# A change to a kernel

A Trainium2 kernel in raw Bass. Each change is traced through the code before it is run; then its result is given, and at the end why.

## The inputs

From the reference program:

~~~python
kernel_name = 'mk_macaron_d1_jaxref_r8_187b8b'
~~~

The reference program's inputs, by name, type and shape:

~~~text
L0_attn_x: float32 [4, 1024, 128]
L0_attn_Wq: float32 [128, 128]
L0_attn_Wk: float32 [128, 128]
L0_attn_Wv: float32 [128, 128]
L0_attn_Wo: float32 [128, 128]
L0_ffn_wqkv: float32 [2, 128, 1536]
L0_ffn_q_scale: float32 [2, 64]
L0_ffn_k_scale: float32 [2, 64]
L0_ffn_wo: float32 [2, 512, 128]
L0_ffn_ln_g: float32 [2, 128]
L0_ffn_ln_b: float32 [2, 128]
L0_ffn_w1: float32 [2, 128, 682]
L0_ffn_b1: float32 [2, 682]
L0_ffn_w2: float32 [2, 341, 128]
L0_ffn_b2: float32 [2, 128]
~~~

## The kernel

This version passes the check below. Parts that the changes do not touch are left out, as marked.

~~~python
from contextlib import ExitStack
import numpy as np
import concourse.bass as bass
from concourse import mybir
F32 = mybir.dt.float32
BF16 = mybir.dt.bfloat16
ALU = mybir.AluOpType
ACT = mybir.ActivationFunctionType
AX = mybir.AxisListType.X
P = 128
B, S = 4, 1024
NT = S // P
TOK = B * S
FH, FD = 8, 64
INNER = FH * FD
# ... lines 16 to 21 left out
CHN = [min(P, HID - P * j) for j in range(CH)]
GH, GD = 16, 8
LN_EPS = 1e-5
BLOCKS = 8
CW = TOK // BLOCKS
# ... lines 27 to 39 left out
class Count:
    def __init__(self, sem, per, by=1, first=1):
        self.sem, self.per, self.by, self.first = sem, per, by, first
    def at(self, layer, n, c):
        return (layer * NT + n) * (self.per * self.by) + (self.first + c * self.by)
def need(eng, count, layer, n, c):
    v = count.at(layer, n, c)
    if not isinstance(v, int) or v > count.first:
        eng.wait_ge(count.sem, v)
def program(nc, x, wqkv, qkscale, wo, w1, w2, cols, rope_cos, rope_sin, bandmask, identb_d, identf_d,
            gw, g_cos, g_sin, causal, stack_ones, out):
    ctx = ExitStack()
    with ctx:
        def sb(name, shape, dt=F32):
            return ctx.enter_context(nc.sbuf_tensor(name, shape, dt))
        def sem(name):
            return ctx.enter_context(nc.semaphore(name))
# ... lines 57 to 62 left out
        ones = sb("ones", [P, P])
# ... lines 64 to 66 left out
        eps = sb("eps", [P, 1])
# ... lines 68 to 80 left out
        qkn = sb("qkn", [P, 2, 2 * INNER])
        t1 = sb("t1", [P, 2, 2 * INNER])
        t2 = sb("t2", [P, 2, 2 * INNER])
# ... lines 84 to 92 left out
        h1 = sb("h1", [P, CW])
        hc = sb("hc", [P, CW])
        hq = sb("hq", [P, CW])
        rstd = sb("rstd", [P, CW])
        hn = sb("hn", [P, CW])
        gel = sb("gel", [P, CH, CW])
        act_t = sb("act_t", [P, CH, CW])
        ps = [ctx.enter_context(nc.psum_tensor(f"ps{i}", [P, 2, 512], F32)) for i in range(2)]
        psr = ctx.enter_context(nc.psum_tensor("psr", [P, 4, 512], F32))
        ps_qk, ps_s = ps
# ... lines 103 to 109 left out
        qst = [slots(t) for t in (prT[:].rearrange("p a u k -> p (a u k)"), qkn[:].rearrange("p a d -> p (a d)"),
# ... lines 111 to 113 left out
        parts = [t.bitcast(BF16)[:, 0:6 * CW].rearrange("p (a j t) -> p a j t", a=2, j=3)
                 for t in (qT[:].rearrange("p b j q -> p (b j q)"), oT[:].rearrange("p j b q -> p (j b q)"),
                           o_all[:, 0:3 * CW], o_all[:, 3 * CW:6 * CW])]
        resid = [t.rearrange("p (a t) -> p a t", a=2) for t in (sqk[:], o_all[:, 6 * CW:8 * CW])]
        y_flat, t1_flat, t2_flat = (t[:].rearrange("p a t -> p (a t)") for t in (y_in, t1, t2))
        def pT(kt, heads, lo, hi):
            n, c = S - kt * P, heads[0]
            if kt == 6:
                buf, at = y_flat, 3 * S
            elif kt == 7:
                buf, at = t2_flat, 3 * 512
            elif kt % 2 == 0:
                buf, at = y_flat, 0
            else:
                buf, at, c = (t1_flat, t2_flat)[c // 2], 0, c % 2
            return buf[:, at + c * n:at + (c + len(heads)) * n].rearrange("p (c n) -> p c n", n=n)[:, :, lo:hi]
        acc = ps_s
# ... lines 131 to 195 left out
        n_mean = sem("n_mean")
        n_cen = sem("n_cen")
        n_sq = sem("n_sq")
        n_var = sem("n_var")
        n_log = sem("n_log")
        n_rstd = sem("n_rstd")
        n_out = sem("n_out")
# ... lines 203 to 253 left out
        def steps(eng, step, layer0):
            for lay in range(layer0, layer0 + DEPTH):
                for n in range(2):
                    step((layer0, lay, n))
                with eng.Fori(2, NT - 1) as n:
# ... lines 259 to 270 left out
        def halves(m):
            return ((slice(0, 64), bass.ds(m * P, P)), (slice(64, P), bass.ds(m * P + 1, P)))
        def chunks(t):
            return t[:].rearrange("p a (c t) -> p (a c) t", t=CW)
# ... lines 275 to 307 left out
        def order(i):
# ... lines 309 to 311 left out
            for s, stream in enumerate(streams):
                at = 0.0
                for n, (cost, names) in enumerate(stream):
                    placed.append((at / whole[s] if whole[s] else n / 100, s, n, names))
                    at += cost
# ... lines 317 to 324 left out
        def max_slot(name):
            return psr[:, 2 * (RING1.index(name) % 2):2 * (RING1.index(name) % 2) + 2, :]
        def exp_slot(name):
            slot = SLOT2[RING2.index(name)]
            return ps_qk[:, slot, :] if slot < 2 else psr[:, slot - 2, :]
# ... lines 330 to 333 left out
        def max_slot_free(eng, name):
            at = RING1.index(name)
            if at >= 2:
                kind, g, *k = RING1[at - 2]
# ... lines 338 to 341 left out
        def exp_slot_free(eng, name):
            at = RING2.index(name)
            if SLOT2[at] >= 2 and GONE2[at] is None:
                eng.wait_ge(nT_sb, GROUPS)
            if GONE2[at] is not None:
                kind, g, k = RING2[GONE2[at]]
# ... lines 348 to 351 left out
        JOBS = [("v", 0), ("o2", 0), ("qkt", 0), ("qkt", 1), ("g", 0), ("g", 1), ("pt", 0), ("pt", 1), ("g", 2),
                ("v", 1), ("o2", 1), ("qkt", 2), ("qkt", 3), ("a", 0), ("a", 1), ("pt", 2), ("pt", 3), ("a", 2),
                ("v", 2), ("o2", 2), ("qkt", 4), ("qkt", 5), ("w2", 0), ("pt", 4), ("pt", 5), ("wo", 0),
                ("v", 3), ("o2", 3), ("qkt", 6), ("qkt", 7), ("mean", 0), ("pt", 6), ("pt", 7), ("var", 0), None, None]
        BANKS = 4
        FREED = {"qkt": qkt_sb, "pt": pt_sb, "o2": o2_sb, "g": gelu_done, "a": glu_done, "w2": yo_done, "wo": y1_done,
                 "mean": hc_done, "var": lnv_done}
        SLOT_LAG = {"qkt": (2, 1), "pt": (2, 2), "o2": (1, 3)}
        STEP_LAG = {"v": 0, "g": 2, "a": 2, "w2": 2, "wo": 1, "mean": 1, "var": 1}
        def bank(kind, number):
            return psr[:, JOBS.index((kind, number)) % BANKS, :]
        def bank_free(eng, cur, kind, number):
            at = JOBS.index((kind, number))
            for places in range(BANKS, 3 * len(JOBS), BANKS):
                gone, j = divmod(len(JOBS) - 1 - at + places, len(JOBS))
# ... lines 367 to 370 left out
                if kind_j in SLOT_LAG:
# ... lines 372 to 374 left out
                    done = per * ((slot - lag) % B) + half + 1
                else:
                    tile = back(cur, gone + STEP_LAG[kind_j])
                    done = number_j + 1
                if tile is not None:
                    if kind_j == "v":
                        need(eng, v_sb[number_j], *tile, 1)
                    else:
                        need(eng, FREED[kind_j], *tile, done)
# ... lines 384 to 386 left out
        def _(sp):
# ... lines 388 to 393 left out
            with sp.Fori(0, NT // 2) as i:
                for u in range(2):
                    sp.wait_ge(xt_ps, 2 * i + u + 1)
                    sp.dma_start(prT[:, u, 0:B, :], x[:, bass.ds((2 * i + u) * P, P), :].rearrange("b p d -> p b d")).then_inc(x_in[u], 16)
# ... lines 398 to 445 left out
            def store_parts(n):
# ... lines 447 to 450 left out
                heads, at = slice(b * GH, (b + 1) * GH), slice(u * CW, (u + 1) * CW)
                sp.dma_start(scratch_q[heads, :, :, at], parts[n % 4][:, 0, :, :]).then_inc(gparts_out[n % 4], 16)
                for j in range(3):
                    sp.dma_start(scratch_k[heads, j, :, at], parts[n % 4][:, 1, j, :]).then_inc(gparts_out[n % 4], 16)
            def load_ones(d):
                sp.dma_start(kst[d][9 * GD:9 * GD + 3, :, :],
                             stack_ones.unsqueeze(1).broadcast_to([3, GROUP, S])).then_inc(tail_in[d], 16)
            def load_stacks(g):
                if g >= DEEP:
                    sp.wait_ge(p2_ps, exp_count(g - DEEP, len(EXP_JOBS) - 1))
                for c in range(GROUP):
                    head = g * GROUP + c
                    q = scratch_q[head:head + 1, :, :, :].rearrange("o d j t -> (o d j) t").unsqueeze(0)
                    sp.dma_start(qst[g % DEEP][0:9 * GD, c, :], q.broadcast_to([3, 3 * GD, S])).then_inc(st_in[g % DEEP][c], 16)
                    k = scratch_k[head:head + 1, :, :, :].rearrange("o j d t -> (o j d) t").unsqueeze(1)
                    sp.dma_start(kst[g % DEEP][0:9 * GD, c, :], k.broadcast_to([3 * GD, 3, S])).then_inc(st_in[g % DEEP][c], 16)
            def store_max(g):
                sp.wait_ge(nT_sb, g + 1)
                for c in range(GROUP):
                    sp.dma_start(qst[g % DEEP][9 * GD:9 * GD + 3, c, :], nT[3 * NT * c:3 * NT * (c + 1), g % 2, :]).then_inc(nT_in[g % 2], 16)
            for b in range(B):
                need(sp, v_lo[b], DEPTH, 0, 1)
                need(sp, v_hi[b], DEPTH, 0, 0)
            for n in range(2 * B):
                store_parts(n)
                if n in (1, 3):
                    for k in (n - 1, n):
                        sp.wait_ge(gparts_out[k], 64)
                    load_ones(n // 2)
                    load_stacks(n // 2)
            for k in range(4):
                sp.wait_ge(gparts_out[k], 128)
            load_ones(2)
            load_stacks(2)
            store_max(0)
            for i in range(GROUPS):
                if 1 <= i < GROUPS - 2:
                    load_stacks(i + 2)
                if i + 1 < GROUPS:
                    store_max(i + 1)
            load_attention(DEPTH)
            load_wo(DEPTH)
            load_mlp(DEPTH)
            steps(sp, step, DEPTH)
            with sp.Fori(0, NT // 2) as i:
                for u in range(2):
                    sp.wait_ge(o_sb, 2 * i + u + 3)
                    sp.dma_start(out[:, bass.ds((2 * i + u) * P, P), :].rearrange("b p d -> p b d"), pr[:, u, 0:B, :]).then_inc(o_out[u], 16)
            for u in range(2):
                sp.wait_ge(o_out[u], 16 * (NT // 2 + 1))
        @block.tensor
        def _(pe):
            for c in credits["tensor"]:
                pe.sem_inc(c.sem, 1)
            pe.wait_ge(const_in, 96)
            pe.wait_ge(memsets, N_MEMSET)
            with pe.Fori(0, NT // 2) as i:
                for u in range(2):
                    pe.wait_ge(x_in[u], 16 * i + 16)
                    pe.wait_ge(xt_sb, 2 * i + u + 1)
                    for b in range(B):
# ... lines 512 to 525 stand in the diff
                def project_v(s):
                    bank_free(pe, cur, "v", s)
                    pe.matmul(bank("v", s), hs[:, s, :], wqkv_s[:, 2 * INNER:], start=True, stop=True).then_inc(v_ps.sem, 1)
                def project_qk(s):
                    if s == 0:
                        if isinstance(tile0[1], int) and tile0[1] == 0:
                            pe.wait_ge(wqkv_in, 16 * (tile0[0] + 1))
                        need(pe, hs_ready, *tile0, 1)
                    need(pe, qkn_done, *tile0, s)
                    for j in range(2):
                        last = pe.matmul(ps_qk[:, j, :], hs[:, s, :], wqkv_s[:, j * INNER:(j + 1) * INNER],
                                         start=True, stop=True)
                    last.then_inc(qk_ps.sem, 1)
                def turn_qk(s):
                    tile, b = item(cur, s, 1)
                    if tile is None:
                        return
                    for j in range(2):
                        need(pe, (rot_done, rotk_done)[j], *tile, b + 1)
                        bank_free(pe, cur, "qkt", 2 * s + j)
                        for i in range(PAIRS):
                            last = pe.transpose(bank("qkt", 2 * s + j)[:, i * P:(i + 1) * P],
                                                t1[:, b % 2, j * INNER + i * P:j * INNER + (i + 1) * P], identf[:])
                        last.then_inc(qkt_ps.sem, 1)
                def scores(s):
                    tile, b = item(cur, s, 1)
                    if tile is None:
                        return
                    need(pe, exp_done, *tile, b)
                    for i in range(2):
                        if i == 1:
                            need(pe, qkt_sb, *tile, 2 * b + 2)
                        pe.matmul(ps_s[:, i, :], identb[:], mask[:, bass.ds(tile[1], 1), :].broadcast_to([P, PAIRS, P]),
                                  start=True, stop=False, skip_group_check=True)
                    for j in range(PAIRS):
                        for w in range(2):
                            for i in range(2):
                                last = pe.matmul(ps_s[w * 64:(w + 1) * 64, i, j * P:(j + 1) * P],
                                                 qT[i * 64:(i + 1) * 64, b, j, w * 64:(w + 1) * 64],
                                                 kT[i * 64:(i + 1) * 64, b, j, w * WIN:w * WIN + P],
                                                 start=False, stop=(j == PAIRS - 1), skip_group_check=True)
                    last.then_inc(s_ps.sem, 1)
                def turn_probs(s):
                    tile, b = item(cur, s, 2)
                    if tile is None:
                        return
                    for h in range(2):
                        need(pe, p_norm, *tile, 2 * b + h + 1)
                        bank_free(pe, cur, "pt", 2 * s + h)
                        for i in range(4):
                            last = pe.transpose(bank("pt", 2 * s + h)[:, i * P:(i + 1) * P], pr[:, b % 2, 4 * h + i, :],
                                                identf[:])
                        last.then_inc(pt_ps.sem, 1)
                def weigh_values(s):
                    tile, b = item(cur, s, 3)
                    if tile is None:
                        return
                    need(pe, v_lo[b], *tile, 1)
                    need(pe, v_hi[b], *tile, 1)
                    bank_free(pe, cur, "o2", s)
# ... lines 586 to 626 left out
                def mean():
                    if tile1 is None:
                        return
                    need(pe, y1_done, *tile1, 1)
                    bank_free(pe, cur, "mean", 0)
                    pe.matmul(bank("mean", 0), ones[:], y_att[:, :, bass.ds(tile1[1] * P, P)], start=True, stop=True).then_inc(mean_ps.sem, 1)
                def variance():
                    if tile1 is None:
                        return
                    need(pe, hq_done, *tile1, 1)
                    bank_free(pe, cur, "var", 0)
                    pe.matmul(bank("var", 0), ones[:], hq[:], start=True, stop=True).then_inc(var_ps.sem, 1)
                for s in range(B):
# ... lines 640 to 651 left out
                    if s == 3:
                        mean()
# ... lines 654 to 663 left out
                    if s == 3:
                        variance()
# ... lines 666 to 671 left out
            pe.wait_ge(n_out, 1 + 2 * BLOCKS)
            for n in range(2 * B):
                z = y_in[:, n // 2, 1 + n % 2 * CW:1 + (n % 2 + 1) * CW]
                upto(pe, grot, 2 * n - 1)
                for j in range(2):
                    last = pe.matmul(ps_qk[:, j, :], gw_s[:, j, :], z, start=True, stop=True)
                last.then_inc(gqk_ps, 1)
                upto(pe, grot, 2 * n)
                for j in range(2):
                    last = pe.matmul(ps_s[:, j, :], gw_s[:, 2 + j, :], z, start=True, stop=True)
                last.then_inc(gqk_ps, 1)
                upto(pe, gv_sb, n - 1)
                for i in range(4):
                    last = pe.matmul(psr[:, n % 2, i * P:(i + 1) * P], z[:, i * P:(i + 1) * P], gw_s[:, 4, :],
# ... lines 686 to 717 left out
                for n, c in enumerate(heads):
                    own = where[:, n * (hi - lo):(n + 1) * (hi - lo)]
                    last = pe.matmul(own, kst[g % DEEP][0:9 * GD + 3, c, kt * P:(kt + 1) * P],
                                     qst[g % DEEP][0:9 * GD + 3, c, kt * P + lo:kt * P + hi], start=True, stop=lo > 0)
                    if lo == 0:
                        last = pe.matmul(own[:, 0:P], identb[:], causal_s[:, 1, :], start=False, stop=True)
                last.then_inc(p2_ps, 1)
            def products(g, kt, half):
                if kt == 0 and half == 0:
                    pe.wait_ge(vh_done, g + 1)
                    pe.wait_ge(zero_done, 1)
                if kt == 0:
                    upto(pe, acc_done, 2 * (g - 1) + half + 1)
                pe.wait_ge(p2_exp, exp_count(g, FIRST[kt + 1] - 1))
                lo = max(kt * P, half * 512)
                for c in range(GROUP):
                    last = pe.matmul(acc[32 * c:32 * c + VW, half, lo - half * 512:512], vh[:, g % 2, c, kt, :],
                                     pT(kt, (c,), lo - kt * P, (half + 1) * 512 - kt * P), start=(kt == 0),
                                     stop=(kt == 4 * half + 3), skip_group_check=True)
                last.then_inc(pv_ps if half else pv_lo, 1)
            def turn_products(g, half):
                exp_slot_free(pe, ("fin", g, half))
                pe.wait_ge(acc_done, 2 * g + half + 1)
                for t in range(4):
                    last = pe.transpose(exp_slot(("fin", g, half))[:, t * P:(t + 1) * P],
                                        acc_sb[:, half * 512 + t * P:half * 512 + (t + 1) * P], identf[:])
                last.then_inc(fin_ps, 1)
            for kind, g, *k in SCHEDULE:
                if kind == "max":
                    max_job(g, *k)
                if kind == "nT":
                    turn_maxima(g)
                if kind == "exp":
                    exp_job(g, *k)
                if kind == "pv":
                    products(g, *k)
                if kind == "fin":
                    turn_products(g, *k)
            with pe.Fori(0, NT // 2) as i:
                for u in range(2):
                    pe.wait_ge(w_stage, 2 * i + u + 1)
                    pe.wait_ge(w_tsb, 2 * i + u + 1)
                    for b in range(B):
                        last = pe.transpose(ps_qk[:, u, b * P:(b + 1) * P], t1[:, u, b * P:(b + 1) * P], identf[:])
                    last.then_inc(w_tps, 1)
                    pe.wait_ge(w_tsb, 2 * i + u + 3)
                    pe.wait_ge(w_done, 2 * i + u + 1)
                    pe.matmul(ps_s[:, u, :], gw_s[:, 5, :], t2[:, u, 0:CW], start=True, stop=True).then_inc(w_ps, 1)
            pe.wait_ge(w_done, NT + 2)
            norm(2, xf)
            steps(pe, step, DEPTH)
            with pe.Fori(0, NT // 2) as i:
                for u in range(2):
                    pe.wait_ge(o_stage, 2 * i + u + 1)
                    pe.wait_ge(o_sb, 2 * i + u + 1)
                    for b in range(B):
                        last = pe.transpose(ps_qk[:, u, b * P:(b + 1) * P], prT[:, u, b, :], identf[:])
                    last.then_inc(o_ps, 1)
        @block.vector
# ... lines 777 to 783 stand in the diff
            dve.memset(ones[:], 1.0 / P).then_inc(memsets, 1)
            dve.memset(eps[:], LN_EPS).then_inc(memsets, 1)
            dve.memset(tiny[:], 1e-37).then_inc(memsets, 1)
            for y in (y_in, y_att, y_mid):
                dve.memset(y[:, :, 0:1], 0.0).then_inc(memsets, 1)
            dve.memset(w2_s[:, 2, :], 0.0).then_inc(memsets, 1)
            dve.memset(hs[:], 0.0).then_inc(memsets, 1)
# ... lines 791 to 811 stand in the diff
                need(dve, qk_ps, lay, n, 0)
                if isinstance(n, int):
                    if lay % DEPTH:
                        need(dve, yo_done, lay - 1, n, 2)
                    else:
                        dve.wait_ge(n_out, 1 + BLOCKS * (2 * (lay // DEPTH) + 1))
                dve.tensor_copy(hs[:], y[:, :, bass.ds(n * P, P)]).then_inc(hs_ready.sem, 1)
            def step(cur):
                ahead, tile0, tile1, tile2 = (back(cur, d) for d in range(-1, 3))
                def sum_exponentials(s):
                    tile, b = item(cur, s, 2)
                    if tile is None:
                        return
                    need(dve, exp_done, *tile, b + 1)
                    dve.tensor_reduce(psum_e[:, b % 2, 0, :], pr[:, b % 2, :, :], axis=AX, op=ALU.add).then_inc(esum_done.sem, 1)
                def reciprocals(s):
                    tile, b = item(cur, s, 2)
                    if tile is None:
                        return
                    need(dve, esum_done, *tile, b + 1)
                    need(dve, p_norm, *tile, 2 * (b - 1))
                    dve.reciprocal(psum_e[:, b % 2, 1, :], psum_e[:, b % 2, 0, :]).then_inc(rsum_done.sem, 1)
                def keep_values(s):
                    if tile0 is None:
                        return
                    need(dve, v_ps, *tile0, s + 1)
                    need(dve, v_lo[s], *tile0, 1)
                    dve.tensor_copy(vown[:, s, :], bank("v", s)).then_inc(v_sb[s].sem, 1)
                def squares(s):
                    need(dve, sq_done, *tile0, s + 1)
                    dve.tensor_reduce(ss[:], sqk[:].rearrange("p (h d) -> p h d", d=FD), axis=AX,
                                      op=ALU.add).then_inc(ss_red.sem, 1)
                def normalise(s):
                    u = s % 2
                    need(dve, rn_done, *tile0, s + 1)
                    need(dve, t2_done, *tile0, 2 * s - 2)
                    need(dve, t1_done, *tile0, s - 1)
                    dve.scalar_tensor_tensor(out=qkn[:, u, :].rearrange("p (h d) -> p h d", d=FD),
                                             in0=rn[:].unsqueeze(2).broadcast_to([P, 2 * FH, FD]), scalar=1e12,
                                             in1=ps_qk[:].rearrange("p a (h d) -> p (a h) d", d=FD),
                                             op0=ALU.min, op1=ALU.mult).then_inc(qkn_done.sem, 1)
                def rope_cosines(s):
                    u = s % 2
                    need(dve, qkn_done, *tile0, s + 1)
                    need(dve, tab_scaled, *tile0, 2)
                    need(dve, qkt_ps, *tile0, 2 * (s - 2) + 2)
                    dve.tensor_tensor(t1[:, u, :].rearrange("p (a h d) -> p a h d", a=2, d=FD),
                                      qkn[:, u, :].rearrange("p (a h d) -> p a h d", a=2, d=FD),
                                      rope_n[:, 0, :, :].unsqueeze(2).broadcast_to([P, 2, FH, FD]),
                                      ALU.mult).then_inc(t1_done.sem, 1)
                def rope_sum(s):
                    u = s % 2
                    need(dve, t2_done, *tile0, 2 * s + 2)
                    need(dve, t1_done, *tile0, s + 1)
                    dve.tensor_tensor(t1[:, u, 0:INNER], t1[:, u, 0:INNER], t2[:, u, 0:INNER], ALU.add).then_inc(rot_done.sem, 1)
                def maxima(s):
                    tile, b = item(cur, s, 1)
                    if tile is None:
                        return
                    need(dve, s_ps, *tile, b + 1)
                    need(dve, exp_done, *tile, b - 1)
                    dve.tensor_reduce(nmax[:, b % 2, :], ps_s[:].rearrange("p a (u k) -> p (a u) k", k=P), axis=AX,
                                      op=ALU.max, negate=True).then_inc(max_done.sem, 1)
                def gated(j):
# ... lines 876 to 879 left out
                    dve.scalar_tensor_tensor(out=act_t[0:CHN[j], j, :], in0=bank("a", j)[0:CHN[j], :],
                                             scalar=cols_s[0:CHN[j], j:j + 1], in1=gel[0:CHN[j], j, :],
                                             op0=ALU.add, op1=ALU.mult).then_inc(glu_done.sem, 1)
                def layer_out():
# ... lines 884 to 888 left out
                    if lay % DEPTH == 0:
                        for rows, at in halves(m):
                            last = dve.scalar_tensor_tensor(out=y_mid[rows, :, at], in0=pv[rows], scalar=cols_s[rows, 8:9],
                                                            in1=y_att[rows, :, at], op0=ALU.add, op1=ALU.add)
# ... lines 893 to 895 left out
                    for rows, at in halves(m):
                        last = dve.scalar_tensor_tensor(out=hv[rows], in0=pv[rows], scalar=cols_s[rows, 8:9],
                                                        in1=y_att[rows, :, at], op0=ALU.add, op1=ALU.add)
                    last.then_inc(yo_done.sem, 1)
                    need(dve, yo_done, lay, m, 1)
                    xv = xT[:, :, bass.ds(m * P, P)]
                    dve.scalar_tensor_tensor(out=xv, in0=hv, scalar=0.5, in1=xv, op0=ALU.mult,
                                             op1=ALU.add).then_inc(yo_done.sem, 1)
                def attention_out():
# ... lines 905 to 909 left out
                    for rows, at in halves(m):
                        last = dve.tensor_tensor(y_att[rows, :, at], bank("wo", 0)[rows].rearrange("p (b t) -> p b t", b=B),
                                                 y[rows, :, at], ALU.add)
                    last.then_inc(y1_done.sem, 1)
                def centre():
# ... lines 915 to 919 left out
                    dve.tensor_tensor(hc[:].rearrange("p (b t) -> p b t", b=B), y_att[:, :, bass.ds(tile1[1] * P, P)],
                                      bank("mean", 0).rearrange("p (b t) -> p b t", b=B), ALU.subtract).then_inc(hc_done.sem, 1)
                def layer_norm():
# ... lines 923 to 926 left out
                    dve.tensor_tensor(hc[:], hc[:], rstd[:], ALU.mult).then_inc(hn_done.sem, 1)
# ... lines 928 to 930 left out
                    dve.tensor_scalar(hn[:], hc[:], cols_s[:, 6:7], cols_s[:, 7:8], ALU.mult,
# ... lines 932 to 973 left out
            def rotated(n, dst, src, tab, part):
                dve.wait_ge(gqk_ps, 2 * n + part + 1)
                upto(dve, gp1, n - 1)
                dve.tensor_tensor(v3(dst, n % 2), src[:], tab[:, n % 2 * CW:(n % 2 + 1) * CW].unsqueeze(1).broadcast_to([P, 2, CW]),
                                  ALU.mult).then_inc(grot, 1)
            def keep_projected_values(n):
                b, u = divmod(n, 2)
                dve.wait_ge(gv_ps, n + 1)
                dve.tensor_scalar(
                    v_all[:, b * S:(b + 1) * S].rearrange("p (h t d) -> p t h d", h=GH, t=NT)[:, 4 * u:4 * u + 4, :, :],
                    psr[:, u, :].rearrange("p (t h d) -> p t h d", t=4, d=GD), 1.0, None, ALU.mult).then_inc(gv_sb, 1)
            for n in range(2 * B + 1):
                if n < 2 * B:
                    rotated(n, t1, ps_qk, gcos, 0)
                if n > 0:
                    dve.wait_ge(gp1, n)
                    upto(dve, gp2, n - 2)
                    dve.tensor_tensor(resid[(n - 1) % 2], v3(t1, (n - 1) % 2), parts[(n - 1) % 4][:, :, 0, :],
                                      ALU.subtract).then_inc(gr1, 1)
                if n < 2 * B:
                    rotated(n, t2, ps_s, gsin, 1)
                if n > 0:
                    dve.wait_ge(gp2, n)
                    dve.tensor_tensor(parts[(n - 1) % 4][:, :, 2, :], resid[(n - 1) % 2], parts[(n - 1) % 4][:, :, 1, :],
                                      ALU.subtract).then_inc(gp3, 1)
# ... lines 999 to 1014 left out
            def split_maxima(g, op):
# ... lines 1016 to 1020 left out
                elif op == 1:
                    dve.wait_ge(n1_done, g + 1)
                    dve.tensor_tensor(nres[:], whole, part[:, :, 0, :], ALU.subtract).then_inc(r1_done, 1)
# ... lines 1024 to 1026 left out
                else:
                    dve.wait_ge(n2_done, g + 1)
                    dve.tensor_tensor(part[:, :, 2, :], nres[:], part[:, :, 1, :], ALU.subtract).then_inc(n3_done, 1)
            def keep_turned(g):
                dve.wait_ge(nT_ps, g + 1)
                if g >= 2:
                    dve.wait_ge(nT_in[g % 2], 64 * (g // 2))
                dve.tensor_copy(nT[:, g % 2, :], max_slot(("nT", g))[0:GROUP * 3 * NT, 0, 0:P // 2].bitcast(BF16)).then_inc(nT_sb, 1)
            def finish(g, half):
                where = exp_slot(("fin", g, half)).rearrange("p (t c w) -> p t c w", c=GROUP, w=32)
                dve.wait_ge(fin_ps, 2 * g + half + 1)
                upto(dve, o_done, 2 * g + half - 1)
                dve.reciprocal(orec[:, half, :, :], where[:, :, :, GD]).then_inc(orec_done, 1)
                dve.wait_ge(orec_done, 2 * g + half + 1)
                dve.tensor_tensor(
                    o_all[:, g * GROUP * NT * GD:(g + 1) * GROUP * NT * GD].rearrange("p (c t d) -> p t c d", c=GROUP, d=GD)[:, 4 * half:4 * half + 4, :, :],
                    where[:, :, :, 0:GD], orec[:, half, :, :].unsqueeze(3).broadcast_to([P, NT // 2, GROUP, GD]),
                    ALU.mult).then_inc(o_done, 1)
            for kind, g, *k in SCHEDULE:
                if kind == "max":
                    maxima_of(g, *k)
                if kind == "split":
                    split_maxima(g, *k)
                if kind == "nT":
                    keep_turned(g)
                if kind == "fin":
                    finish(g, *k)
            with dve.Fori(0, NT // 2) as i:
                for u in range(2):
                    dve.wait_ge(w_tps, 2 * i + u + 1)
                    dve.wait_ge(o_done, 2 * GROUPS)
                    dve.tensor_scalar(t1[:, u, 0:CW].rearrange("p (b h d) -> p b h d", b=B, d=GD),
                                      o_all.rearrange("p (b h t d) -> p b h t d", b=B, h=GH, d=GD)[:, :, :, bass.ds(2 * i + u, 1), :].rearrange("p b h o d -> p b h (o d)"),
                                      1.0, None, ALU.mult).then_inc(w_stage, 1)
                for u in range(2):
                    dve.wait_ge(w_ps, 2 * i + u + 1)
                    xv = xT[:, :, bass.ds((2 * i + u) * P, P)]
                    dve.tensor_tensor(xv, xv, ps_s[:, u, :].rearrange("p (b t) -> p b t", b=B), ALU.add).then_inc(w_done, 1)
            dve.wait_ge(w_done, NT + 2)
            for y in (y_in, y_att, y_mid):
                dve.memset(y[:, :, 0:1], 0.0).then_inc(zero_done, 1)
            dve.wait_ge(zero_done, 4)
            norm(2, xf, y_in, True)
            stage(DEPTH, 0)
            steps(dve, step, DEPTH)
            with dve.Fori(0, NT // 2) as i:
                for u in range(2):
                    dve.wait_ge(o_ps, 2 * i + u + 1)
                    dve.tensor_scalar(prT[:, u, 0:B, :], xT[:, :, bass.ds((2 * i + u) * P, P)], 1.0, None, ALU.mult).then_inc(o_stage, 1)
        @block.scalar
        def _(act):
            for c in credits["scalar"]:
                act.sem_inc(c.sem, 1)
            act.sem_inc(xt_sb, 2)
            act.sem_inc(o_sb, 2)
            act.wait_ge(memsets, N_MEMSET)
            with act.Fori(0, NT // 2) as i:
                for u in range(2):
                    act.wait_ge(xt_ps, 2 * i + u + 3)
# ... lines 1086 to 1103 stand in the diff
                    if tile0 is None:
                        return
                    need(act, v_ps, *tile0, s + 1)
                    need(act, v_lo[s], *tile0, 1)
                    act.activation(vown[:, s, :], bank("v", s), ACT.Copy).then_inc(v_sb[s].sem, 1)
                def keep_outputs(s):
                    tile, b = item(cur, s, 3)
                    if tile is None:
                        return
                    need(act, wo_ps, *tile, 0)
                    need(act, o2_ps, *tile, b + 1)
                    act.activation(oT[:, :, b, :], bank("o2", s).rearrange("p (j q) -> p j q", j=PAIRS),
                                   ACT.Copy).then_inc(o2_sb.sem, 1)
                def squares(s):
                    if tile0 is None:
                        return
                    need(act, qk_ps, *tile0, s + 1)
                    need(act, ss_red, *tile0, s)
                    act.activation(sqk[:], ps_qk[:].rearrange("p a c -> p (a c)"), ACT.Square).then_inc(sq_done.sem, 1)
                def inverse_norms(s):
                    if tile0 is None:
                        return
                    need(act, ss_red, *tile0, s + 1)
                    act.activation(lnss[:], ss[:], ACT.Ln, bias=tiny[:]).then_inc(rn_log.sem, 1)
                    need(act, rn_log, *tile0, s + 1)
                    act.activation(rn[:], lnss[:], ACT.Exp, scale=-0.5).then_inc(rn_done.sem, 1)
                def keep_qk(s):
                    tile, b = item(cur, s, 1)
                    if tile is None:
                        return
                    need(act, qkt_ps, *tile, 2 * b + 1)
                    act.activation(qT[:, b, :, :], bank("qkt", 2 * s).rearrange("p (j q) -> p j q", j=PAIRS),
                                   ACT.Copy).then_inc(qkt_sb.sem, 1)
                    need(act, qkt_ps, *tile, 2 * b + 2)
                    need(act, k_carry, *tile, b + 1)
                    act.activation(kT[:, b, :, WIN:WIN + P], bank("qkt", 2 * s + 1).rearrange("p (j t) -> p j t", j=PAIRS),
                                   ACT.Copy).then_inc(qkt_sb.sem, 1)
                def keep_probs(s):
                    tile, b = item(cur, s, 2)
                    if tile is None:
                        return
                    need(act, o2_ps, *tile, b - 1)
                    for h in range(2):
                        need(act, pt_ps, *tile, 2 * b + h + 1)
                        act.activation(prT[:, b % 2, 4 * h:4 * h + 4, :].rearrange("p u q -> p (u q)"),
                                       bank("pt", 2 * s + h), ACT.Copy).then_inc(pt_sb.sem, 1)
                def exponentials(s):
                    tile, b = item(cur, s, 1)
                    if tile is None:
                        return
                    u = b % 2
                    need(act, max_done, *tile, b + 1)
                    need(act, pt_ps, *tile, 2 * (b - 2) + 2)
                    for j in range(UNITS):
                        last = act.activation(pr[:, u, j, :], ps_s[:, j // 4, (j % 4) * P:(j % 4 + 1) * P], ACT.Exp,
                                              bias=nmax[:, u, j:j + 1])
                    last.then_inc(exp_done.sem, 1)
                def gelu(j):
                    if tile2 is None:
                        return
                    need(act, g_ps, *tile2, j + 1)
                    act.activation(gel[0:CHN[j], j, :], bank("g", j)[0:CHN[j], :], ACT.Gelu,
                                   bias=cols_s[0:CHN[j], 3 + j:4 + j]).then_inc(gelu_done.sem, 1)
                def square_centred():
# ... lines 1168 to 1170 left out
                    act.activation(hq[:], hc[:], ACT.Square).then_inc(hq_done.sem, 1)
                def deviation():
# ... lines 1173 to 1175 left out
                    act.activation(hq[:], bank("var", 0), ACT.Ln, bias=eps[:]).then_inc(lnv_done.sem, 1)
                    need(act, lnv_done, *tile1, 1)
                    act.activation(rstd[:], hq[:], ACT.Exp, scale=-0.5).then_inc(rstd_done.sem, 1)
# ... lines 1179 to 1206 left out
            for n in range(2 * B + 1):
# ... lines 1208 to 1210 left out
                if n < 2 * B:
# ... lines 1212 to 1214 left out
                    act.activation(parts[n % 4][:, :, 0, :], v3(t1, n % 2), ACT.Copy).then_inc(gp1, 1)
            act.wait_ge(gp3, 2 * B)
            def exponentials_of(g, k):
# ... lines 1218 to 1223 left out
                act.activation(pT(kt, heads, lo, hi), exp_slot(("exp", g, k))[:, 0:len(heads) * (hi - lo)].rearrange("p (c n) -> p c n", c=len(heads)),
                               ACT.Exp, scale=float(GD) ** -0.5).then_inc(p2_exp, 1)
# ... lines 1226 to 1237 left out
            with act.Fori(0, NT // 2) as i:
                for u in range(2):
                    act.wait_ge(w_tps, 2 * i + u + 3)
                    act.activation(t2[:, u, 0:CW], ps_qk[:, u, :], ACT.Copy).then_inc(w_tsb, 1)
# ... lines 1242 to 1244 left out
            with act.Fori(0, NT // 2) as i:
                for u in range(2):
                    act.wait_ge(o_ps, 2 * i + u + 3)
                    act.wait_ge(o_out[u], 16 * i + 16)
                    act.activation(pr[:, u, 0:B, :].rearrange("p b t -> p (b t)"), ps_qk[:, u, :], ACT.Copy).then_inc(o_sb, 1)
        @block.gpsimd
        def _(pool):
            for c in credits["gpsimd"]:
                pool.sem_inc(c.sem, 1)
            pool.sem_inc(xt_ps, 2)
            pool.sem_inc(o_ps, 2)
            for c in (w_tps, w_tsb, w_done):
                pool.sem_inc(c, 2)
            for u in range(2):
                pool.sem_inc(o_out[u], 16)
            def scale_tables(lay, n):
# ... lines 1261 to 1263 left out
                for i, tab in enumerate((ropec, ropes)):
                    pool.tensor_tensor(rope_n[:, i, :, :], tab[:, bass.ds(n, 1), :, :].rearrange("p o a d -> p (o a) d"),
                                       scl[:, i, :, :], ALU.mult).then_inc(tab_scaled.sem, 1)
            def step(cur):
                def carry_keys(tile, b):
                    pool.tensor_copy(kT[:, b, :, 0:WIN], kT[:, b, :, P:P + WIN]).then_inc(k_carry.sem, 1)
                for s in range(B):
# ... lines 1271 to 1273 left out
                    if tile is not None:
                        need(pool, rsum_done, *tile, b + 1)
                        for h in range(2):
                            half = pr[:, b % 2, 4 * h:4 * h + 4, :]
                            pool.tensor_tensor(half, half, psum_e[:, b % 2, 1, 4 * h:4 * h + 4].unsqueeze(2).broadcast_to([P, 4, P]),
                                               ALU.mult).then_inc(p_norm.sem, 1)
                    tile = back(cur, 0)
                    if tile is not None:
# ... lines 1282 to 1285 left out
                        for a in range(2):
                            src = qkn[:, u, :].rearrange("p (a h d) -> p a h d", a=2, d=FD)[:, :, :, (1 - a) * 32:(2 - a) * 32]
                            dst = t2[:, u, :].rearrange("p (a h d) -> p a h d", a=2, d=FD)[:, :, :, a * 32:(a + 1) * 32]
                            tab = rope_n[:, 1, :, a * 32:(a + 1) * 32].unsqueeze(2).broadcast_to([P, 2, FH, 32])
                            pool.tensor_tensor(dst, src, tab, ALU.mult).then_inc(t2_done.sem, 1)
# ... lines 1291 to 1294 left out
                        pool.tensor_tensor(t1[:, u, INNER:], t1[:, u, INNER:], t2[:, u, INNER:], ALU.add).then_inc(rotk_done.sem, 1)
                        carry_keys(tile, s)
            steps(pool, step, 0)
            for n in range(2 * B):
                pool.wait_ge(grot, 2 * n + 2)
                pool.tensor_tensor(t1[:, n % 2, :], t1[:, n % 2, :], t2[:, n % 2, :], ALU.add).then_inc(gsum, 1)
# ... lines 1301 to 1313 left out
def rope_tables():
# ... lines 1315 to 1320 left out
    scale = (base[None, :] ** power[:, None]).astype(np.float32)
    cos, sin = np.cos(freqs), np.sin(freqs)
    both = lambda a, b: np.stack([np.concatenate([a * scale * 8.0, b * scale * 8.0], 1),
                                  np.concatenate([a / scale, b / scale], 1)], 1)
# ... lines 1325 to 1339 left out
def kernel(L0_attn_x, L0_attn_Wq, L0_attn_Wk, L0_attn_Wv, L0_attn_Wo, L0_ffn_wqkv, L0_ffn_q_scale, L0_ffn_k_scale,
# ... lines 1341 to 1366 left out
    arrays["stack_ones"] = np.ones((3, S), ml_dtypes.bfloat16)
# ... lines 1368 to 1373 left out
~~~

## The check

Each version is built for the chip and then run in the instruction-level simulator with its race detector on. The run must end, and the outputs must be finite and agree with the reference within bounds. A version can fail by a data race, a semaphore race, a deadlock, NaN or inf, wrong values, a read of memory that it has not written, or a refusal by the build. The simulator fills memory that was never written with NaN and refuses most reads of bytes that still belong to an earlier tile.

## Change 1, to the kernel above

~~~diff
--- before.py
+++ after.py
@@ -512,14 +512,22 @@
                         last = pe.transpose(ps_qk[:, u, b * P:(b + 1) * P], prT[:, u, b, :], identf[:])
                     last.then_inc(xt_ps, 1)
             def norm(k, src):
-                with pe.Fori(0, BLOCKS // 4) as i:
-                    for u in range(4):
-                        pe.wait_ge(n_cen, 1 + k * BLOCKS + 4 * i)
-                        pe.matmul((ps_qk, ps_s)[u // 2][:, u % 2, :], ones[:], src[:, bass.ds((4 * i + u) * CW, CW)],
-                                  start=True, stop=True).then_inc(n_mean, 1)
-                    for u in range(4):
-                        pe.wait_ge(n_sq, k * BLOCKS + 4 * i + u + 1)
-                        pe.matmul(psr[:, u, :], ones[:], chunks(t1)[:, u, :], start=True, stop=True).then_inc(n_var, 1)
+                def mean(c):
+                    if c >= 4:
+                        pe.wait_ge(n_cen, k * BLOCKS + c - 3)
+                    pe.matmul((ps_qk, ps_s)[c % 4 // 2][:, c % 2, :], ones[:], src[:, c * CW:(c + 1) * CW],
+                              start=True, stop=True).then_inc(n_mean, 1)
+                def variance(c):
+                    pe.wait_ge(n_sq, k * BLOCKS + c + 1)
+                    if c >= 4:
+                        pe.wait_ge(n_log, k * BLOCKS + c - 3)
+                    pe.matmul(psr[:, c % 4, :], ones[:], chunks(t1)[:, c % 4, :], start=True, stop=True).then_inc(n_var, 1)
+                for c in range(4):
+                    mean(c)
+                for c in range(BLOCKS):
+                    variance(c)
+                    if c + 4 < BLOCKS:
+                        mean(c + 4)
             xf = xT[:, :, :].rearrange("p b t -> p (b t)")
             def step(cur):
                 tile0, tile1, tile2 = (back(cur, d) for d in range(3))
@@ -777,7 +785,6 @@
         def _(dve):
             for c in credits["vector"]:
                 dve.sem_inc(c.sem, 1)
-            dve.sem_inc(n_cen, 1)
             dve.sem_inc(n_out, 1)
             for buf in (kT[:], vown[:], vprev[:]):
                 dve.memset(buf, 0.0).then_inc(memsets, 1)
@@ -791,21 +798,26 @@
             dve.wait_ge(memsets, N_MEMSET)
             dve.wait_ge(const_in, 96)
             def norm(k, src, dst, skewed):
-                done = 1 + k * BLOCKS
-                with dve.Fori(0, BLOCKS // 4) as i:
-                    for u in range(4):
-                        dve.wait_ge(n_mean, k * BLOCKS + 4 * i + u + 1)
-                        dve.wait_ge(n_out, done + 4 * i)
-                        dve.tensor_tensor(chunks(qkn)[:, u, :], src[:, bass.ds((4 * i + u) * CW, CW)],
-                                          (ps_qk, ps_s)[u // 2][:, u % 2, :], ALU.subtract).then_inc(n_cen, 1)
-                    for u in range(4):
-                        dve.wait_ge(n_rstd, k * BLOCKS + 4 * i + u + 1)
-                        dve.wait_ge(n_cen, done + 4 * i + u + 1)
-                        for rows, at in ((slice(0, 64), 0), (slice(64, P), 1)) if skewed else ((slice(0, P), 1),):
-                            last = dve.tensor_tensor(
-                                dst[rows, bass.ds(2 * i + u // 2, 1), at + (u % 2) * CW:at + (u % 2 + 1) * CW].rearrange("p a t -> p (a t)"),
-                                chunks(qkn)[rows, u, :], chunks(t2)[rows, u, :], ALU.mult)
-                        last.then_inc(n_out, 1)
+                def centred(c):
+                    dve.wait_ge(n_mean, k * BLOCKS + c + 1)
+                    if c >= 4:
+                        dve.wait_ge(n_out, 1 + k * BLOCKS + c - 3)
+                    dve.tensor_tensor(chunks(qkn)[:, c % 4, :], src[:, c * CW:(c + 1) * CW],
+                                      (ps_qk, ps_s)[c % 4 // 2][:, c % 2, :], ALU.subtract).then_inc(n_cen, 1)
+                def scaled(c):
+                    dve.wait_ge(n_rstd, k * BLOCKS + c + 1)
+                    dve.wait_ge(n_cen, k * BLOCKS + c + 1)
+                    for rows, at in ((slice(0, 64), 0), (slice(64, P), 1)) if skewed else ((slice(0, P), 1),):
+                        at += c % 2 * CW
+                        last = dve.tensor_tensor(dst[rows, c // 2, at:at + CW], chunks(qkn)[rows, c % 4, :],
+                                                 chunks(t2)[rows, c % 4, :], ALU.mult)
+                    last.then_inc(n_out, 1)
+                for c in range(4):
+                    centred(c)
+                for c in range(BLOCKS):
+                    scaled(c)
+                    if 1 <= c and c + 3 < BLOCKS:
+                        centred(c + 3)
             def stage(lay, n):
                 y = (y_in, y_mid)[lay % DEPTH]
                 dve.wait_ge(v_ps.sem, v_ps.at(lay, n, 0))
@@ -1086,18 +1098,21 @@
                     act.activation(xT[:, :, bass.ds((2 * i + u) * P, P)], ps_qk[:, u, :].rearrange("p (b t) -> p b t", b=B),
                                    ACT.Copy).then_inc(xt_sb, 1)
             def norm(k):
-                done = 1 + k * BLOCKS
-                with act.Fori(0, BLOCKS // 4) as i:
-                    for u in range(4):
-                        act.wait_ge(n_cen, done + 4 * i + u + 1)
-                        act.activation(chunks(t1)[:, u, :], chunks(qkn)[:, u, :], ACT.Square).then_inc(n_sq, 1)
-                    for u in range(4):
-                        act.wait_ge(n_var, k * BLOCKS + 4 * i + u + 1)
-                        act.wait_ge(n_out, done + 4 * i)
-                        act.activation(chunks(t2)[:, u, :], psr[:, u, :], ACT.Ln, bias=eps[:]).then_inc(n_log, 1)
-                    for u in range(4):
-                        act.wait_ge(n_log, k * BLOCKS + 4 * i + u + 1)
-                        act.activation(chunks(t2)[:, u, :], chunks(t2)[:, u, :], ACT.Exp, scale=-0.5).then_inc(n_rstd, 1)
+                def squared(c):
+                    act.wait_ge(n_cen, k * BLOCKS + c + 1)
+                    act.activation(chunks(t1)[:, c % 4, :], chunks(qkn)[:, c % 4, :], ACT.Square).then_inc(n_sq, 1)
+                def inverted(c):
+                    act.wait_ge(n_var, k * BLOCKS + c + 1)
+                    if c >= 4:
+                        act.wait_ge(n_out, 1 + k * BLOCKS + c - 3)
+                    act.activation(chunks(t2)[:, c % 4, :], psr[:, c % 4, :], ACT.Ln, bias=eps[:]).then_inc(n_log, 1)
+                    act.wait_ge(n_log, k * BLOCKS + c + 1)
+                    act.activation(chunks(t2)[:, c % 4, :], chunks(t2)[:, c % 4, :], ACT.Exp, scale=-0.5).then_inc(n_rstd, 1)
+                for c in range(BLOCKS + 3):
+                    if c < BLOCKS:
+                        squared(c)
+                    if c >= 3:
+                        inverted(c - 3)
             def step(cur):
                 tile0, tile1, tile2 = (back(cur, d) for d in range(3))
                 def keep_values(s):
~~~

### Trace

1. The diff in order.
 - PE `norm`: the `Fori` of two trips becomes Python functions `mean(c)` and `variance(c)`. It touches `ps_qk`/`ps_s` (four banks), `psr` banks 0 to 3, t1 chunks, and semaphores `n_mean`, `n_cen`, `n_sq`, `n_var`, with a new wait on `n_log`.
 - DVE prologue: the credit `dve.sem_inc(n_cen, 1)` goes; the `n_out` credit of 1 stays.
 - DVE `norm`: `centred(c)` and `scaled(c)` replace the two inner loops. They touch the qkn and t2 chunks, `dst`, and `n_mean`, `n_cen`, `n_rstd`, `n_out`.
 - ACT `norm`: `squared(c)` and `inverted(c)` run skewed by three. They touch t1, qkn, t2, psr, and `n_cen`, `n_sq`, `n_var`, `n_log`, `n_rstd`, `n_out`.

2. Shapes and indices. `BLOCKS` is 8 and `CW` is 4096/8 = 512. `chunks(t)` turns [P, 2, 1024] into four chunks of 512, so `c % 4` is in range. `(ps_qk, ps_s)[c % 4 // 2][:, c % 2, :]` gives ps_qk bank 0, ps_qk bank 1, ps_s bank 0, ps_s bank 1 for c = 0..3, the same places as the old `u // 2`, `u % 2`. `dst[rows, c // 2, at:at + CW]` with `at += c % 2 * CW` gives, for c = 7, row 3 and columns 512 or 513 onward, matching the old `2 * i + u // 2` with i = 1, u = 3. `at` is rebound for each tuple, so the addition does not accumulate. Each matmul output is 512 fp32 values, one PSUM bank, as the Trainium skill's PSUM page requires. This closes.

3. Credit on `n_cen`. Is every shown wait adjusted to a count with no credit? Centred(c) of norm k is increment number 8k + c + 1. `mean(c)` waits `k * BLOCKS + c - 3`, which is centred(c-4). `scaled(c)` and `squared(c)` wait `k * BLOCKS + c + 1`, which is centred(c). All match zero credit. Any further use of `n_cen` would stand in left-out lines; none is printed.

4. PSUM reuse on PE. Can mean(4) overwrite ps_qk bank 0 under a DVE read? It waits `n_cen` at 8k + 1, the completion of centred(0), the reader. Can variance(4) overwrite psr bank 0 under the Ln? It waits `n_log` at 8k + 1, the Ln of block 0. Block 7 waits 8k + 4 in both cases, the readers of block 3. The counts are exact.

5. SBUF reuse. qkn chunk 0 is rewritten by centred(4), which waits `n_out >= 1 + 8k + 1`; with the credit of 1 that is scaled(0), the last reader. squared(0) also read that chunk, and scaled(0) follows it through `n_sq`, `n_var`, `n_log`, `n_rstd`. t1 chunk 0 is rewritten by squared(4) after centred(4), hence after variance(0). t2 chunk 0 is rewritten by inverted(4) after `n_out` 8k + 2. No race appears in these pairs if the queues advance.

6. Do the queues advance? Each engine's order follows from its Python loops.
 - PE: mean 0, 1, 2, 3; variance(0), mean(4); variance(1), mean(5); variance(2), mean(6); variance(3), mean(7); variance(4) to variance(7).
 - DVE: centred 0, 1, 2, 3. At c = 0, scaled(0) alone, since `1 <= c` is false. At c = 1, scaled(1), centred(4). At c = 2, scaled(2), centred(5). At c = 4, scaled(4), centred(7). Then scaled 5, 6, 7.
 - ACT: c = 0, 1, 2 give squared(0), squared(1), squared(2). c = 3 gives squared(3), inverted(0). c = 4 gives squared(4), inverted(1). c = 7 gives squared(7), inverted(4). c = 8 to 10 give inverted 5, 6, 7.

7. Run for k = 0 with values. PE issues means 0 to 3, so `n_mean` = 4. DVE finishes centred 0 to 3, so `n_cen` = 4. ACT finishes squared 0 to 3, so `n_sq` = 4. PE runs variance(0), mean(4) (`n_cen` >= 1), variance(1), mean(5), variance(2), mean(6), variance(3), mean(7) (`n_cen` >= 4). Then variance(4) waits for `n_sq` >= 5. At that point `n_var` = 4 and `n_mean` = 8. ACT runs inverted(0), so `n_log` = 1 and `n_rstd` = 1. DVE runs scaled(0), so `n_out` = 2.

8. The next trip on each queue.
 - ACT at c = 4 begins with squared(4): `act.wait_ge(n_cen, k * BLOCKS + c + 1)`, that is `n_cen >= 5`. The value is 4.
 - DVE at c = 1 begins with scaled(1): `dve.wait_ge(n_rstd, k * BLOCKS + c + 1)`, that is `n_rstd >= 2`. The value is 1.
 - The fifth `n_cen` increment comes from centred(4), placed after scaled(1) in DVE's order.
 - The second `n_rstd` increment comes from inverted(1), placed after squared(4) in ACT's order.

9. Can anything break this ring? A wait on an engine's stream holds everything behind it; the Trainium skill's PSUM page states that the ScalarE and VectorE queues are strict FIFO, and no later entry is let past the wait. The surplus increment on `n_cen` has been removed, and block 4 is the first number past what the four centred calls supply. The surplus on `n_out` (value 2, need 2 for centred(4)) does not help, because centred(4) is not reached. No printed line adds to `n_rstd` outside `inverted`; the passing code counted it from zero with `k * BLOCKS + 4 * i + u + 1`. PE is blocked on `n_sq >= 5`, fed only by squared(4), so it cannot help either.

10. Was the old order free of this? ACT issued all four squares, four Lns and four Exps of a trip before the next square, and DVE all four scaled calls before the next centred. At block 4 both queues had already finished block 3, so no ring existed. The new skews differ: DVE puts scaled(c-3) ahead of centred(c), while ACT puts inverted(c-3) behind squared(c). For c = 4 this is scaled(1) needing inverted(1), which follows squared(4), which needs centred(4).

11. Weighing. Indices, PSUM guards and SBUF guards close. The ring of scaled(1), inverted(1), squared(4), centred(4) is certain on every schedule, from the first norm, and depends only on printed loops. It comes before any output. The forecast is a hang with DVE on `n_rstd >= 2`, ACT on `n_cen >= 5` and PE on `n_sq >= 5`.

Verdict before the run: it deadlocks (chance of passing: 2 in 100).

### Result

The version deadlocked.

~~~text
DeadlockException: Deadlock detected!
simulate(): machine quiescent with 17 timeline(s) still parked — deadlock:
  core 0 I-100: parked on SemWait { wait: SyncWait { sync_type: semaphore, id: 120, ant_name: Some("v_sb0"), wait_mode: sem_ge_imm, wait_value: Some(2), wait_reg: None }, receive_overhead_ns: 0 }
  core 0 I-11610: parked on SemWait { wait: SyncWait { sync_type: semaphore, id: 169, ant_name: Some("n_rstd"), wait_mode: sem_ge_imm, wait_value: Some(2), wait_reg: None }, receive_overhead_ns: 11 }
  core 0 I-15437: parked on SemWait { wait: SyncWait { sync_type: semaphore, id: 165, ant_name: Some("n_cen"), wait_mode: sem_ge_imm, wait_value: Some(5), wait_reg: None }, receive_overhead_ns: 8 }
  core 0 I-20207: parked on SemWait { wait: SyncWait { sync_type: semaphore, id: 108, ant_name: Some("qkn_done"), wait_mode: sem_ge_imm, wait_value: Some(2), wait_reg: None }, receive_overhead_ns: 8 }
[cut]
~~~

## Trying a fix

Steps 8 and 9 found this ring: the message parks I-11610 on `n_rstd` at 2 and I-15437 on `n_cen` at 5, and is cut after `qkn_done`. DVE must issue `centred(4)` before `scaled(1)`; that keeps ACT's skew of three and matches PE's `mean(c + 4)`.

~~~diff
--- before.py
+++ after.py
@@ -817,6 +817,6 @@
                 for c in range(BLOCKS):
                     scaled(c)
-                    if 1 <= c and c + 3 < BLOCKS:
-                        centred(c + 3)
+                    if c + 4 < BLOCKS:
+                        centred(c + 4)
             def stage(lay, n):
                 y = (y_in, y_mid)[lay % DEPTH]
~~~

After `scaled(0)` the wait of `centred(4)` on `n_out >= 2` holds, and `mean(4)` follows `variance(0)`. Then `squared(4)` gets `n_cen` 5 and `inverted(1)` follows. In general `squared(c + 3)` needs only `scaled(c - 1)`, which `inverted(c - 1)` has fed. The reuse guards and counts are unchanged. The remaining risk is a use of `n_cen` or an ordering at a norm's start in left-out lines, which the hang hid; that seems small. Chance of passing: 89 in 100.

The patched version passed the check.

The pass confirms that this ring was the only fault that the check met. The patched version was not run on a chip. The patch cures the fault and gives up only the one-block delay of `centred(4)` to `centred(7)`, each of which now directly follows `scaled(c - 4)` for its own block `c`. "DVE must issue" is too strong: ACT could put `inverted(c - 3)` ahead of `squared(c)` in every pass of its loop that has both instead (not run). "Needs only `scaled(c - 1)`" is false: `centred(c + 3)` also waits on `n_mean`. The forecast's remaining risk guessed at left-out lines.

## Why change 1 failed

A wait holds all later work of its engine, as the Trainium skill's PSUM page has it for ScalarE and VectorE, whose queues it gives as strict FIFO. Before the change each engine finished a stage for all four blocks of a trip before the next trip's first block, so no wait had its supplier queued behind it. By that rule a chip would hang too, ending in a timeout (not run).

The trace in hindsight. The forecast was right. Steps 6 to 9 decided it: they wrote out each queue's order, ran the counts and named both blocked waits with the values that the message prints. The patched version bears them out, since moving `centred` one block earlier on DVE alone ends the hang. Step 9's wait of PE on `n_sq` >= 5 agrees with the code, but the printed part of the message does not show it. Step 3 left uses of `n_cen` in left-out lines open; the printed waits suffice for the deadlock, and the pass met no fault from such a use. The trace named no second fault, and the check found none in the patched version.

To carry over. When a block pipeline is re-skewed on several in-order engines, write each engine's issue order past the prologue and check that no wait depends, through the other engines' waits and queue orders, on work queued behind itself; counts and buffer guards can all be exact and the orders still form a ring.
